# A change to a kernel

A Trainium2 kernel in raw Bass. Each change is traced through the code before it is run; then its result is given, and at the end why.

## The inputs

From the reference program:

~~~python
kernel_name = 'mk_flamingo_gated_d1_seqx_r4_b0d138'
~~~

The reference program's inputs, by name, type and shape:

~~~text
x: float32 [2, 512, 1024]
ctx_4096: float32 [2, 1024, 1024]
g_xattn: float32 [1]
g_ffn: float32 [1]
L0_xattn_x1_scale: float32 [1]
L0_xattn_x1_zp: float32 [1]
L0_xattn_x2_scale: float32 [1]
L0_xattn_x2_zp: float32 [1]
L0_ffn_gate_t: int32 [3584, 1024]
L0_ffn_up_t: int32 [3584, 1024]
L0_ffn_down_t: int32 [1024, 3584]
L0_ffn_gate_s: float32 [3584]
L0_ffn_up_s: float32 [3584]
L0_ffn_down_s: float32 [1024]
~~~

## The kernel

This version passes the check below.

~~~python
from contextlib import ExitStack
import concourse.bass as bass
from concourse import mybir
ALU = mybir.AluOpType
ACT = mybir.ActivationFunctionType
AX = mybir.AxisListType
F32 = mybir.dt.float32
F16 = mybir.dt.float16
I32 = mybir.dt.int32
RMAX = bass.bass_isa.ReduceOp.max
P = 128
HALF = 512
EPS = 1e-5
MAGIC = 1.5 * 2.0 ** 23
QMIN, QMAX, QMID = 0.0, 255.0, 128.0
XSCALE = 1024.0
SEED = float(0x5F3759DF)
def flamingo_block(nc, x, ctx_in, gu_t, down_t, gate_up_s, down_s,
                   scalars, out):
    B, S, H = x.shape
    FT = gu_t.shape[0]
    KT = H // P
    TT = S // P
    NH = H // HALF
    FX = 16
    U = 4
    assert B == 2 and TT == 4 and NH == 2 and S == HALF and FT % U == 0 and FX == TT * U
    N_X = [0, 0]
    N_G0 = N_X[0] + TT
    N_X[1] = N_G0 + FX
    N_G0B = N_X[1] + 1 + TT
    N_D0 = N_G0B + FT - FX
    N_G1 = N_D0 + TT
    N_D1 = N_G1 + FT
    POOL_LO = 2
    POOL_SUM = 4
    N_SUM = KT - POOL_SUM
    A_SLOTS = ((0, 0), (0, 1), (1, 0), (2, 0))
    x_rows = x.rearrange("b (t p) h -> (b t) p h", p=P)
    out_rows = out.rearrange("b (t p) h -> (b t) p h", p=P)
    ctx_rows = ctx_in.rearrange("b (k p) n -> b k p n", p=P)
    with ExitStack() as stack:
        def sb(name, shape, dt):
            return stack.enter_context(nc.sbuf_tensor(name, shape, dt))
        def sem(name):
            return stack.enter_context(nc.semaphore(name))
        ps = stack.enter_context(nc.psum_tensor("ps", [P, 4, 2, HALF], F32))
        ps_all = ps[:, :, :, :].rearrange("p s h n -> p (s h n)")
        ps16 = ps_all.bitcast(F16).rearrange("p (s h n) -> p s h n", s=4, h=2)
        hid = sb("hid", [P, FT, 2, HALF], F16)
        down = sb("down", [P, FT, H], F16)
        ring = sb("ring", [P, 2, 2, KT, P], F16)
        xT = sb("xT", [P, KT, 2, S], F16)
        x1 = sb("x1", [P, B * TT, H], F32)
        gu_stage = sb("gu_stage", [P, 2, 2 * H], I32)
        down_stage = sb("down_stage", [P, H], I32)
        silu = sb("silu", [P, 2, HALF], F32)
        hfull = sb("hfull", [P, 2, HALF], F32)
        down_scale = sb("down_scale", [P, H], F32)
        dtmp = sb("dtmp", [P, 2, HALF], F32)
        q_sum, pool_sum = (dtmp[:, j, :].bitcast(F16) for j in range(2))
        hid_tail = hid[:, FX:FT, :, :].rearrange("p f a n -> p (f a n)")
        q_ctx = hid_tail[:, 0:KT * H].rearrange("p (k n) -> p k n", k=KT)
        aT = hid_tail[:, KT * H:KT * H + KT * S].rearrange("p (k n) -> p k n", k=KT)
        down_head = down[:, 0:FX, :].rearrange("p f n -> p (f n)").bitcast(F32)
        ctx0_stage = down_head.rearrange("p (k n) -> p k n", k=KT)
        down_tail = down[:, FX:FT, :].rearrange("p f n -> p (f n)")
        a_q = down_tail[:, 0:TT * H].rearrange("p (t n) -> p t n", t=TT)
        tail32 = down_tail[:, TT * H:].bitcast(F32).rearrange("p (c n) -> p c n", n=H)
        xq_tmp = tail32[:, 0, :]
        ctx1_stage = tail32[:, 2:4, :]
        xq_tmps0 = [tail32[:, t, :] for t in range(TT)]
        y0 = [ctx0_stage[:, t, :] for t in range(TT)]
        junk = [y0[:2], [tail32[:, 2, :], tail32[:, 3, :]]]
        y_own = silu[:, :, :].rearrange("p a n -> p (a n)")
        hl_own = hfull[:, :, :].rearrange("p a n -> p (a n)").bitcast(F16).rearrange("p (c n) -> p c n", c=2)
        hl0 = [down[:, 2 * (TT + t):2 * (TT + t) + 2, :] for t in range(TT)]
        ident = sb("ident", [P, P], F16)
        ones = sb("ones", [P, P], F16)
        c1_parts = sb("c1_parts", [P, 2, P], F16)
        scal = sb("scal", [P, 6], F32)
        S1, Z1, S2, Z2, GX, GF = (scal[:, j:j + 1] for j in range(6))
        der = sb("der", [P, 20], F32)
        (R1, R2, C1, C2, KC, CC, TX, TF, BND, POW, IPW, DSC, MG, MU, NG, NU, CCK, CC2) = (
            der[:, j:j + 1] for j in range(18))
        mm_in = der[:, 12:14]
        mm_out = sb("mm_out", [P, 2], F32)
        gus = sb("gus", [P, 2, FT], F32)
        gs_eff = sb("gs_eff", [P, FT], F32)
        us_eff = sb("us_eff", [P, FT], F32)
        stats = sb("stats", [P, TT, 2, 6], F32)
        meanvar = sb("meanvar", [P, TT, 2], F32)
        newton = sb("newton", [P, 3, TT], F32)
        ln1 = sb("ln1", [P, TT, 2], F32)
        ln2 = sb("ln2", [P, 3, B * TT], F32)
        x1_sum = sb("x1_sum", [P, B * TT], F32)
        rows = sb("rows", [P, TT], F32)
        rowc = sb("rowc", [P, TT], F32)
        consts_in = sem("consts_in")
        ffn_scale_in = sem("ffn_scale_in")
        x_in = [sem(f"x_in{t}") for t in range(B * TT)]
        x_half_in = sem("x_half_in")
        ctx0_in = [sem(f"ctx0_in{k}") for k in range(KT)]
        ctx1_in = [sem(f"ctx1_in{j}") for j in range(2)]
        gu_in = [sem(f"gu_in{j}") for j in range(2)]
        down_in = sem("down_in")
        out_done = sem("out_done")
        pool_step = sem("pool_step")
        ident_ready = sem("ident_ready")
        scale_max = sem("scale_max")
        dve_step = sem("dve_step")
        act_step = sem("act_step")
        consts_ready = sem("consts_ready")
        tanh_ready = sem("tanh_ready")
        maxes_ready = sem("maxes_ready")
        ln1_ready = sem("ln1_ready")
        xq_normed = sem("xq_normed")
        mean_ready = sem("mean_ready")
        squares_ready = sem("squares_ready")
        xq_affine = sem("xq_affine")
        a_ready = sem("a_ready")
        rows_ready = sem("rows_ready")
        ctx_affine = sem("ctx_affine")
        ctx_affine2 = sem("ctx_affine2")
        rowc_ready = sem("rowc_ready")
        x_ready = sem("x_ready")
        q_ready = sem("q_ready")
        aT_ready = sem("aT_ready")
        ctx_summed = sem("ctx_summed")
        pool_summed = sem("pool_summed")
        column_done = sem("column_done")
        a_turned = sem("a_turned")
        cross_done = sem("cross_done")
        y_ready = sem("y_ready")
        hi_ready = sem("hi_ready")
        lo_ready = sem("lo_ready")
        pool_lo_ready = sem("pool_lo_ready")
        y_turned = sem("y_turned")
        xT_hi = sem("xT_hi")
        xT_lo = sem("xT_lo")
        slot_free = sem("slot_free")
        gate_cast = sem("gate_cast")
        up_cast = sem("up_cast")
        down_cast = sem("down_cast")
        gate_done = sem("gate_done")
        up_done = sem("up_done")
        silu_ready = sem("silu_ready")
        hid_hi = sem("hid_hi")
        hid_lo = sem("hid_lo")
        down_done = sem("down_done")
        out_ready = sem("out_ready")
        block = stack.enter_context(nc.Block())
        @block.sync
        def _(sp):
            sp.dma_start(x1[:, 0, :], x_rows[0]).then_inc(x_in[0], 16)
            sp.dma_start(scal[:, :], scalars.partition_broadcast(P)).then_inc(consts_in, 16)
            for t in range(1, TT - 1):
                sp.dma_start(x1[:, t, :], x_rows[t]).then_inc(x_in[t], 16)
            for n, arrived in enumerate((x_in[TT - 1], x_half_in)):
                cols = slice(n * HALF, (n + 1) * HALF)
                sp.dma_start(x1[:, TT - 1, cols], x_rows[TT - 1][:, cols]).then_inc(arrived, 16)
            for k in range(KT):
                sp.dma_start(ctx0_stage[:, k, :], ctx_rows[0, k]).then_inc(ctx0_in[k], 16)
            sp.dma_start(gus[:, :, :], gate_up_s).then_inc(ffn_scale_in, 16)
            sp.dma_start(down_scale[:, :], down_s.partition_broadcast(P)).then_inc(ffn_scale_in, 16)
            for f in range(2):
                sp.dma_start(gu_stage[:, f, :], gu_t[f]).then_inc(gu_in[f], 16)
            for t in range(TT, 2 * TT):
                sp.dma_start(x1[:, t, :], x_rows[t]).then_inc(x_in[t], 16)
            def load_gu(count, f, j):
                sp.wait_ge(gate_cast, count - 1)
                sp.wait_ge(up_cast, count - 1)
                sp.dma_start(gu_stage[:, j % 2, :], gu_t[f]).then_inc(gu_in[j % 2], 16)
            def load_down(f, first=False):
                if not first:
                    sp.wait_ge(down_cast, f)
                sp.dma_start(down_stage[:, :], down_t[f]).then_inc(down_in, 16)
            def turn_a(i, first):
                for j in range(U):
                    if j < 2:
                        if not first:
                            sp.wait_ge(q_ready, KT + 2 * i + j - 1)
                        else:
                            sp.wait_ge(a_ready, TT)
                        sp.dma_start(ctx1_stage[:, j, :], ctx_rows[1, 2 * i + j]).then_inc(ctx1_in[j], 16)
                    load_down(i * U + j, first=first and j == 0)
                    load_gu(i * U + j + 3, i * U + j + 3, j + 1)
            load_gu(2, 2, 0)
            turn_a(0, True)
            with sp.Fori(1, FX // U) as i:
                turn_a(i, False)
            with sp.Fori(FX // U, FT // U - 1) as i:
                for j in range(U):
                    load_down(i * U + j)
                    load_gu(i * U + j + 3, i * U + j + 3, j + 1)
            for j in range(U):
                f = FT - U + j
                load_down(f)
                load_gu(f + 3, (f + 3) % FT, j + 1)
            with sp.Fori(0, FT // U - 1) as i:
                for j in range(U):
                    load_gu(i * U + j + 3 + FT, i * U + j + 3, j + 1)
            load_gu(2 * FT - 1, FT - 1, 1)
        @block.gpsimd
        def _(pool):
            nc.gpsimd.memset(ident[:, :], 0.0).then_inc(pool_step, 1)
            nc.gpsimd.memset(ones[:, :], 1.0).then_inc(ident_ready, 1)
            pool.wait_ge(pool_step, 1)
            nc.gpsimd.affine_select(out=ident[:, :], in_=ident[:, :], compare_op=ALU.not_equal, fill=1.0,
                                    base=0, pattern=[[-1, P]], channel_multiplier=1).then_inc(ident_ready, 1)
            pool.wait_ge(consts_ready, 1)
            for k in range(1, KT, 2):
                tile = ctx0_stage[:, k, :]
                pool.wait_ge(ctx0_in[k], 16)
                nc.gpsimd.tensor_scalar(tile, tile, R2, Z2, ALU.mult, ALU.add).then_inc(ctx_affine2, 1)
            for k in range(1, POOL_SUM):
                if k > 1:
                    pool.wait_ge(pool_summed, k - 1)
                pool.wait_ge(q_ready, k + 1)
                nc.gpsimd.tensor_tensor(pool_sum, q_ctx[:, 0, :] if k == 1 else pool_sum, q_ctx[:, k, :],
                                        ALU.add).then_inc(pool_summed, 1)
            pool.wait_ge(y_ready, POOL_LO + 1)
            pool.wait_ge(hi_ready, POOL_LO + 1)
            nc.gpsimd.tensor_tensor(hl0[POOL_LO][:, 1, :], y0[POOL_LO], hl0[POOL_LO][:, 0, :],
                                    ALU.subtract).then_inc(pool_lo_ready, 1)
            pool.wait_ge(maxes_ready, 2)
            nc.gpsimd.partition_all_reduce(mm_out[:, :], mm_in, P, RMAX).then_inc(scale_max, 1)
        @block.tensor
        def _(pe):
            def warm_up(n, slot):
                for _ in range(n):
                    pe.matmul(ps[:, slot, 1, 0:P], ones[:, :], ones[:, :], start=True, stop=True)
            def a_transposes(b, t, slot, bank):
                pe.wait_ge(a_ready, b * TT + t + 1)
                for k in range(KT):
                    mm = pe.transpose(ps16[:, slot, bank, k * P:(k + 1) * P],
                                      a_q[:, t, k * P:(k + 1) * P], ident[:, :])
                mm.then_inc(a_turned, 1)
            def cross_k(t, k, last=False):
                for n in range(NH):
                    mm = pe.matmul(ps[:, t, n, :], aT[:, k, t * P:(t + 1) * P],
                                   q_ctx[:, k, n * HALF:(n + 1) * HALF], start=(k == 0), stop=last)
                return mm
            def column_part(slot, alone=False):
                for part in range(2):
                    for n in range(NH):
                        mm = pe.matmul(ps[:, slot, n, :], c1_parts[:, part, :],
                                       q_sum[:, n * HALF:(n + 1) * HALF],
                                       start=(alone and part == 0), stop=(part == 1))
                return mm
            def cross0():
                pe.wait_ge(aT_ready, TT)
                for k in range(KT):
                    pe.wait_ge(q_ready, k + 1)
                    for t in range(TT - 1):
                        cross_k(t, k)
                for k in range(KT // 2):
                    cross_k(TT - 1, k)
                pe.wait_ge(consts_ready, 2)
                pe.wait_ge(ctx_summed, N_SUM)
                for t in range(TT - 1):
                    column_part(t).then_inc(cross_done, 1)
                for k in range(KT // 2, KT):
                    cross_k(TT - 1, k)
                column_part(TT - 1).then_inc(cross_done, 1)
            def cross1():
                pe.wait_ge(slot_free, N_X[1] - 2)
                a_transposes(1, TT - 1, 0, 1)
                pe.wait_ge(q_ready, 2 * KT - 1)
                for t in (1, 0, 2, 3):
                    if t == 0:
                        pe.wait_ge(aT_ready, 2 * TT)
                    pe.wait_ge(slot_free, N_X[1] - 3 + t if t < TT - 1 else N_X[1] + 1)
                    for k in range(KT):
                        if (t, k) == (1, KT - 1):
                            pe.wait_ge(q_ready, 2 * KT)
                        mm = cross_k(t, k, last=(k == KT - 1))
                    if t == 1:
                        pe.wait_ge(ctx_summed, N_SUM + KT)
                        pe.wait_ge(slot_free, N_X[1])
                        column_part(TT - 1, alone=True).then_inc(column_done, 1)
                    else:
                        mm.then_inc(cross_done, 2 if t == 0 else 1)
            def y_transposes(hl, slot):
                for part in range(2):
                    for k in range(KT):
                        mm = pe.transpose(ps16[:, slot, part, k * P:(k + 1) * P],
                                          hl[:, part, k * P:(k + 1) * P], ident[:, :])
                mm.then_inc(y_turned, 1)
            def gate_up_tokens(j, g, cols):
                for k in range(KT):
                    for part in range(2):
                        mm = pe.matmul(ps[:, j, g, cols], ring[:, j % 2, g, k, :], xT[:, k, part, cols],
                                       start=(k == 0 and part == 0), stop=(k == KT - 1 and part == 1))
                return mm
            def gate_up(count, before, j, row=None):
                pe.wait_ge(slot_free, before - 3)
                if row is not None:
                    a_transposes(1, row, j, 1)
                for g, cast, done in ((0, gate_cast, gate_done), (1, up_cast, up_done)):
                    pe.wait_ge(cast, count + 1)
                    if row is not None and g == 1:
                        pe.wait_ge(aT_ready, TT + row + 1)
                    gate_up_tokens(j, g, slice(0, S)).then_inc(done, 1)
            def down_tile(b, t, slot, freed, by_half=False, in_middle=None):
                pe.wait_ge(slot_free, freed)
                order = ([(f, part, n) for n in range(NH) for f in range(FT) for part in range(2)] if by_half
                         else [(f, part, n) for f in range(FT) for part in range(2) for n in range(NH)])
                for at, (f, part, n) in enumerate(order):
                    if (f, part, n) == (FT - 1, 0, 0):
                        pe.wait_ge(hid_lo, (b + 1) * FT)
                        pe.wait_ge(hid_hi, (b + 1) * FT)
                        pe.wait_ge(down_cast, FT)
                    if in_middle and (f, part, n) == (FT // 2, 0, 0):
                        in_middle()
                    mm = pe.matmul(ps[:, slot, n, :], hid[:, f, part, bass.ts(t, P)],
                                   down[:, f, n * HALF:(n + 1) * HALF],
                                   start=(f == 0 and part == 0), stop=(f == FT - 1 and part == 1))
                    if f == FT - 1 and part == 1:
                        mm.then_inc(down_done, 1)
            pe.wait_ge(ident_ready, 2)
            pe.wait_ge(x_half_in, 16)
            warm_up(64, TT - 1)
            pe.wait_ge(xq_normed, 1)
            warm_up(60, TT - 1)
            for t, (slot, bank) in enumerate(A_SLOTS):
                a_transposes(0, t, slot, bank)
                if t % 2:
                    warm_up(14, TT - 1)
            cross0()
            pe.wait_ge(slot_free, N_X[0] + 1)
            warm_up(70, 0)
            pe.wait_ge(squares_ready, TT)
            warm_up(60, 0)
            pe.wait_ge(y_ready, 1)
            warm_up(30, 0)
            def first_half(f):
                pe.wait_ge(xT_lo, TT // 2)
                pe.wait_ge(xT_hi, TT // 2)
                pe.wait_ge(gate_cast, f + 1)
                pe.wait_ge(up_cast, f + 1)
                for g in range(2):
                    gate_up_tokens(f, g, slice(0, S // 2))
            def turn_y0(t):
                pe.wait_ge(slot_free, N_X[0] + t + 1)
                if t == POOL_LO:
                    pe.wait_ge(pool_lo_ready, 1)
                else:
                    pe.wait_ge(lo_ready, t + 1 if t < POOL_LO else t)
                y_transposes(hl0[t], t)
            turn_y0(0)
            turn_y0(1)
            first_half(0)
            turn_y0(2)
            turn_y0(3)
            first_half(1)
            pe.wait_ge(xT_lo, TT)
            pe.wait_ge(xT_hi, TT)
            for f in range(2):
                for g, done in ((0, gate_done), (1, up_done)):
                    gate_up_tokens(f, g, slice(S // 2, S)).then_inc(done, 1)
            for f in range(2, U):
                gate_up(f, N_G0 + f, f)
            with pe.Fori(1, FX // U) as i:
                for j in range(U):
                    gate_up(i * U + j, N_G0 + i * U + j, j, row=i - 1 if j == 0 else None)
            cross1()
            with pe.Fori(FX // U, FT // U) as i:
                for j in range(U):
                    gate_up(i * U + j, N_G0B - FX + i * U + j, j)
            pe.wait_ge(hid_lo, FT - 1)
            pe.wait_ge(hid_hi, FT - 1)
            pe.wait_ge(down_cast, FT - 1)
            with pe.Fori(0, TT // 2) as i:
                for j in range(2):
                    def turn_y1():
                        pe.wait_ge(lo_ready, TT + 2 * i + j)
                        pe.wait_ge(xT_hi, 2 * i + j + TT - 1)
                        pe.wait_ge(xT_lo, 2 * i + j + TT - 1)
                        pe.wait_ge(slot_free, N_D0)
                        y_transposes(hl_own, 2 * j + 1)
                    down_tile(0, i * 2 + j, 2 * j, N_D0 + 2 * i + j - 1, in_middle=turn_y1)
            pe.wait_ge(slot_free, N_G1 - 1)
            pe.wait_ge(xT_lo, 2 * TT)
            pe.wait_ge(xT_hi, 2 * TT)
            with pe.Fori(0, FT // U) as i:
                for j in range(U):
                    if j == 2:
                        pe.wait_ge(slot_free, N_G1)
                    gate_up(FT + i * U + j, N_G1 + i * U + j, j)
            pe.wait_ge(hid_lo, 2 * FT - 1)
            pe.wait_ge(hid_hi, 2 * FT - 1)
            with pe.Fori(0, TT - 1) as t:
                down_tile(1, t, t, N_D1 + t - 3)
            down_tile(1, TT - 1, TT - 1, N_D1 + TT - 4, by_half=True)
        @block.scalar
        def _(act):
            def affine(dst, src, scale, bias):
                return nc.scalar.activation(dst, src, ACT.Identity, scale=scale, bias=bias)
            def rows_affine(b, t, tmp):
                act.wait_ge(xq_normed, b * TT + t + 1)
                affine(tmp, tmp, R1, Z1).then_inc(xq_affine, 1)
            def row_sums(b, t, tmp):
                act.wait_ge(a_ready, b * TT + t + 1)
                if not (isinstance(t, int) and b * TT + t == 0):
                    act.wait_ge(rows_ready, b * TT + t)
                nc.scalar.activation(tmp, a_q[:, t, :], ACT.Copy,
                                     accum_out=rows[:, t:t + 1] if isinstance(t, int) else rows[:, bass.ds(t, 1)]
                                     ).then_inc(rows_ready, 1)
            def ctx_aff(stage):
                affine(stage, stage, R2, Z2).then_inc(ctx_affine, 1)
            def row_part(b):
                act.wait_ge(rows_ready, (b + 1) * TT)
                affine(rowc[:, :], rows[:, :], CC2, CCK).then_inc(rowc_ready, 1)
                act.wait_ge(rowc_ready, b + 1)
                for t in range(TT):
                    row = x1[:, b * TT + t, :]
                    nc.scalar.activation(row, row, ACT.Identity, bias=rowc[:, t:t + 1]).then_inc(x_ready, 1)
            def squares(b):
                for t in range(TT):
                    T = b * TT + t
                    act.wait_ge(mean_ready, T + 1)
                    if t >= 2:
                        act.wait_ge(squares_ready, T - 1)
                    nc.scalar.activation(junk[b][t % 2], x1[:, T, :], ACT.Square, bias=ln2[:, 0, T:T + 1],
                                         accum_out=ln2[:, 1, T:T + 1]).then_inc(squares_ready, 1)
            def aT_copy(b, t, slot, bank):
                act.wait_ge(a_turned, b * TT + t + 1)
                nc.scalar.copy(aT[:, :, bass.ts(t, P)],
                               ps16[:, slot, bank, :].rearrange("p (k m) -> p k m", k=KT)).then_inc(aT_ready, 1)
            def high_part(n, y, hl):
                act.wait_ge(y_ready, n + 1)
                nc.scalar.copy(hl[:, 0, :], y).then_inc(hi_ready, 1)
            def xT_copy(n, t, slot):
                act.wait_ge(y_turned, n + 1)
                nc.scalar.copy(xT[:, :, 0, bass.ts(t, P)],
                               ps16[:, slot, 0, :].rearrange("p (k m) -> p k m", k=KT)).then_inc(xT_hi, 1)
            def store_row(t):
                for n in range(NH):
                    act.wait_ge(out_ready, NH * t + n + 1)
                    act.dma_start(out_rows[t][:, n * HALF:(n + 1) * HALF],
                                  x1[:, t, n * HALF:(n + 1) * HALF]).then_inc(out_done, 16)
            def cast_gate(count, j):
                act.wait_ge(gu_in[j % 2], 16 * (count // 2 + 1) if isinstance(count, int)
                            else (count - j % 2) * 8 + 16)
                nc.scalar.copy(ring[:, j % 2, 0, :, :].rearrange("p k m -> p (k m)"),
                               gu_stage[:, j % 2, 0:H]).then_inc(gate_cast, 1)
            def hidden_step(count, f, before, j, cast=True, before_hi=None):
                act.wait_ge(gate_done, count + 1)
                act.wait_ge(slot_free, before - 1)
                nc.scalar.activation(silu[:, j % 2, :], ps[:, j, 0, :], ACT.Silu,
                                     scale=gs_eff[:, bass.ds(f, 1)]).then_inc(silu_ready, 1)
                if cast:
                    cast_gate(count + 2, j)
                if before_hi:
                    before_hi()
                act.wait_ge(slot_free, before + 1)
                nc.scalar.copy(hid[:, f, 0, :], hfull[:, j % 2, :]).then_inc(hid_hi, 1)
            act.wait_ge(consts_in, 16)
            nc.scalar.activation(der[:, 6:8], scal[:, 4:6], ACT.Tanh).then_inc(tanh_ready, 1)
            act.wait_ge(consts_ready, 1)
            def ctx0_affine(k):
                act.wait_ge(ctx0_in[k], 16)
                ctx_aff(ctx0_stage[:, k, :])
            ctx0_affine(0)
            ctx0_affine(2)
            for t in range(TT):
                rows_affine(0, t, xq_tmps0[t])
            for t, (slot, bank) in enumerate(A_SLOTS):
                aT_copy(0, t, slot, bank)
            ctx0_affine(4)
            ctx0_affine(6)
            for t in range(TT):
                row_sums(0, t, xq_tmp)
            row_part(0)
            for f in range(2):
                cast_gate(f, f)
                nc.scalar.copy(ring[:, f, 1, :, :].rearrange("p k m -> p (k m)"),
                               gu_stage[:, f, H:2 * H]).then_inc(up_cast, 1)
            squares(0)
            for t in range(TT - 1):
                high_part(t, y0[t], hl0[t])
            for t in range(2):
                xT_copy(t, t, t)
            high_part(TT - 1, y0[TT - 1], hl0[TT - 1])
            for t in range(2, TT):
                xT_copy(t, t, t)
            act.wait_ge(consts_ready, 3)
            with act.Fori(0, FX // U) as i:
                for j in range(U):
                    hidden_step(i * U + j, i * U + j, N_G0 + i * U + j, j,
                                before_hi=(lambda: aT_copy(1, i, 0, 1)) if j == U - 1 else None)
                    if j == 0:
                        rows_affine(1, i, xq_tmp)
                    if j == 2:
                        row_sums(1, i, xq_tmp)
                    if j < 2:
                        act.wait_ge(ctx1_in[j], (i + 1) * 16)
                        ctx_aff(ctx1_stage[:, j, :])
            row_part(1)
            squares(1)
            with act.Fori(FX // U, FT // U) as i:
                for j in range(U):
                    hidden_step(i * U + j, i * U + j, N_G0B - FX + i * U + j, j)
            with act.Fori(0, TT // 2) as i:
                for j in range(2):
                    t = i * 2 + j
                    act.wait_ge(y_turned, t + TT)
                    high_part(t + TT, y_own, hl_own)
                    xT_copy(t + TT, t, 2 * j + 1)
                    store_row(t)
            with act.Fori(0, FT // U - 1) as i:
                for j in range(U):
                    hidden_step(FT + i * U + j, i * U + j, N_G1 + i * U + j, j)
            for j in range(U):
                f = FT - U + j
                hidden_step(FT + f, f, N_G1 + f, j, cast=j < U - 2)
            with act.Fori(TT, 2 * TT) as t:
                store_row(t)
            act.wait_ge(out_done, 16 * NH * B * TT)
        @block.vector
        def _(dve):
            chain = [0]
            def link(ins, base=None):
                chain[0] += 1
                ins.then_inc(dve_step, 1)
                dve.wait_ge(dve_step, chain[0] if base is None else base + chain[0])
            def step(ins):
                chain[0] += 1
                ins.then_inc(dve_step, 1)
            def settle():
                dve.wait_ge(dve_step, chain[0])
            V = nc.vector
            def inv_std(var, y):
                h = newton[:, 2, :]
                link(V.tensor_scalar(y.bitcast(I32), var.bitcast(I32), 1, None, ALU.logical_shift_right))
                link(V.tensor_scalar(y.bitcast(I32), y.bitcast(I32), -1.0, SEED, ALU.mult, ALU.add))
                for _ in range(3):
                    link(V.scalar_tensor_tensor(h, y, -0.5, y, ALU.mult, ALU.mult))
                    link(V.tensor_tensor(h, h, var, ALU.mult))
                    link(V.scalar_tensor_tensor(y, h, 1.5, y, ALU.add, ALU.mult))
            def row_stats(b, t):
                dve.wait_ge(x_in[b * TT + t], 16)
                V.bn_stats(stats[:, t, 0, :], x1[:, b * TT + t, 0:HALF])
                if (b, t) == (0, TT - 1):
                    dve.wait_ge(x_half_in, 16)
                step(V.bn_stats(stats[:, t, 1, :], x1[:, b * TT + t, HALF:H]))
            def first_stats():
                settle()
                for t in range(TT):
                    step(V.bn_aggr(meanvar[:, t, :], stats[:, t, :, :].rearrange("p a s -> p (a s)")))
                settle()
                link(V.tensor_scalar(newton[:, 0, :], meanvar[:, :, 1], EPS, None, ALU.add))
                inv_std(newton[:, 0, :], newton[:, 1, :])
                V.tensor_copy(ln1[:, :, 0], meanvar[:, :, 0])
                link(V.tensor_copy(ln1[:, :, 1], newton[:, 1, :]))
            def first_norm(b, t, tmp):
                V.tensor_scalar(tmp, x1[:, t + b * TT, :], ln1[:, t, 0:1], ln1[:, t, 1:2],
                                ALU.subtract, ALU.mult).then_inc(xq_normed, 1)
            def to_integers(tmp, dst, done):
                V.tensor_scalar(dst, tmp, MAGIC, -(MAGIC + QMID), ALU.add, ALU.add).then_inc(done, 1)
            def quantise(tmp, dst, done, base=None):
                link(V.tensor_scalar(tmp, tmp, QMIN, QMAX, ALU.max, ALU.min), base)
                to_integers(tmp, dst, done)
            def quantise_two(tmps, dsts, done):
                for tmp in tmps:
                    step(V.tensor_scalar(tmp, tmp, QMIN, QMAX, ALU.max, ALU.min))
                for j in range(2):
                    dve.wait_ge(dve_step, chain[0] - 1 + j)
                    to_integers(tmps[j], dsts[j], done)
            def add_ctx(n, a, b):
                V.tensor_tensor(q_sum, a, b, ALU.add).then_inc(ctx_summed, 1)
                dve.wait_ge(ctx_summed, n + 1)
            def residual(b):
                if b == 1:
                    dve.wait_ge(column_done, 1)
                    for t in range(TT):
                        dve.wait_ge(x_ready, TT + t + 1)
                        column = V.scalar_tensor_tensor(
                            x1[:, TT + t, :], ps[:, TT - 1, :, :].rearrange("p a n -> p (a n)"), CC,
                            x1[:, TT + t, :], ALU.mult, ALU.add)
                    column.then_inc(slot_free, 1)
                    dve.wait_ge(slot_free, N_X[1] + 1)
                for t in range(TT):
                    T = b * TT + t
                    dve.wait_ge(x_ready, T + 1)
                    dve.wait_ge(cross_done, T + 1)
                    V.scalar_tensor_tensor(x1[:, T, :], ps[:, t, :, :].rearrange("p a n -> p (a n)"), CC,
                                           x1[:, T, :], ALU.mult, ALU.add,
                                           accum_out=x1_sum[:, T:T + 1]).then_inc(slot_free, 1)
                    dve.wait_ge(slot_free, N_X[b] + b + 1 + t)
                    V.tensor_scalar(ln2[:, 0, T:T + 1], x1_sum[:, T:T + 1], -1.0 / H, None,
                                    ALU.mult).then_inc(mean_ready, 1)
                dve.wait_ge(squares_ready, (b + 1) * TT)
                mine = slice(b * TT, (b + 1) * TT)
                link(V.tensor_scalar(newton[:, 0, :], ln2[:, 1, mine], 1.0 / H, EPS, ALU.mult, ALU.add))
                inv_std(newton[:, 0, :], newton[:, 1, :])
                link(V.tensor_scalar(ln2[:, 2, mine], newton[:, 1, :], XSCALE, None, ALU.mult))
            def second_norm(n, y):
                V.tensor_scalar(y, x1[:, n, :], ln2[:, 0, bass.ds(n, 1)], ln2[:, 2, bass.ds(n, 1)],
                                ALU.add, ALU.mult).then_inc(y_ready, 1)
            def low_part(n, y, hl):
                dve.wait_ge(y_ready, n + 1)
                dve.wait_ge(hi_ready, n + 1)
                V.tensor_tensor(hl[:, 1, :], y, hl[:, 0, :], ALU.subtract).then_inc(lo_ready, 1)
            def xT_copy(n, t, slot):
                dve.wait_ge(y_turned, n + 1)
                V.tensor_copy(xT[:, :, 1, bass.ts(t, P)],
                              ps16[:, slot, 1, :].rearrange("p (k m) -> p k m", k=KT)).then_inc(xT_lo, 1)
            def cast_up(count, j):
                dve.wait_ge(gu_in[j % 2], 16 * (count // 2 + 1) if isinstance(count, int)
                            else (count - j % 2) * 8 + 16)
                V.tensor_copy(ring[:, j % 2, 1, :, :].rearrange("p k m -> p (k m)"),
                              gu_stage[:, j % 2, H:2 * H]).then_inc(up_cast, 1)
            def cast_down(f):
                dve.wait_ge(down_in, f * 16 + 16)
                V.tensor_copy(down[:, f, :], down_stage[:, :]).then_inc(down_cast, 1)
            def hidden_step(count, f, before, j, cast=True):
                dve.wait_ge(up_done, count + 1)
                dve.wait_ge(silu_ready, count + 1)
                V.scalar_tensor_tensor(hfull[:, j % 2, :], ps[:, j, 1, :], us_eff[:, bass.ds(f, 1)],
                                       silu[:, j % 2, :], ALU.mult, ALU.mult).then_inc(slot_free, 1)
                if cast:
                    cast_up(count + 2, j)
                dve.wait_ge(slot_free, before + 1)
                dve.wait_ge(hid_hi, count + 1)
                V.tensor_tensor(hid[:, f, 1, :], hfull[:, j % 2, :], hid[:, f, 0, :],
                                ALU.subtract).then_inc(hid_lo, 1)
            def finish(b, t, slot, base):
                for n in range(NH):
                    T, cols = t + b * TT, slice(n * HALF, (n + 1) * HALF)
                    dve.wait_ge(down_done, NH * T + n + 1)
                    ins = V.tensor_tensor(dtmp[:, n, :], ps[:, slot, n, :], down_scale[:, cols], ALU.mult)
                    if n == 0:
                        link(ins, base)
                    else:
                        ins.then_inc(slot_free, 1)
                        dve.wait_ge(slot_free, (N_D0 if b == 0 else N_D1) + t + 1)
                    V.tensor_tensor(x1[:, T, cols], dtmp[:, n, :], x1[:, T, cols], ALU.add).then_inc(out_ready, 1)
                dve.wait_ge(out_ready, NH * T + NH)
            dve.wait_ge(consts_in, 16)
            V.reciprocal(R1, S1)
            V.reciprocal(R2, S2)
            V.tensor_scalar(C1, Z1, -1.0, QMID, ALU.mult, ALU.add)
            link(V.tensor_scalar(C2, Z2, -1.0, QMID, ALU.mult, ALU.add))
            V.scalar_tensor_tensor(KC, C1, float(H), C2, ALU.mult, ALU.mult)
            dve.wait_ge(tanh_ready, 1)
            link(V.scalar_tensor_tensor(CC, TX, S1, S2, ALU.mult, ALU.mult))
            V.tensor_scalar(CC2, C2, CC, None, ALU.mult)
            V.tensor_scalar(CCK, KC, CC, None, ALU.mult).then_inc(consts_ready, 1)
            dve.wait_ge(ident_ready, 2)
            link(V.tensor_scalar(c1_parts[:, 0, :], ones[:, :], C1, None, ALU.mult))
            V.scalar_tensor_tensor(c1_parts[:, 1, :], ones[:, :], C1, c1_parts[:, 0, :], ALU.mult,
                                   ALU.subtract).then_inc(consts_ready, 1)
            for t in range(TT):
                row_stats(0, t)
            first_stats()
            for t in range(TT):
                first_norm(0, t, xq_tmps0[t])
            for t in range(0, TT, 2):
                dve.wait_ge(xq_affine, t + 2)
                quantise_two(xq_tmps0[t:t + 2], [a_q[:, t + j, :] for j in range(2)], a_ready)
            for k in range(0, KT, 2):
                dve.wait_ge(ctx_affine, k // 2 + 1)
                dve.wait_ge(ctx_affine2, k // 2 + 1)
                quantise_two([ctx0_stage[:, k + j, :] for j in range(2)], [q_ctx[:, k + j, :] for j in range(2)],
                             q_ready)
            dve.wait_ge(q_ready, KT)
            for n in range(N_SUM - 1):
                add_ctx(n, q_ctx[:, POOL_SUM, :] if n == 0 else q_sum, q_ctx[:, POOL_SUM + n + 1, :])
            dve.wait_ge(pool_summed, POOL_SUM - 1)
            add_ctx(N_SUM - 1, q_sum, pool_sum)
            residual(0)
            second_norm(0, y0[0])
            second_norm(1, y0[1])
            second_norm(2, y0[2])
            low_part(0, y0[0], hl0[0])
            low_part(1, y0[1], hl0[1])
            second_norm(3, y0[3])
            xT_copy(0, 0, 0)
            xT_copy(1, 1, 1)
            dve.wait_ge(ffn_scale_in, 16 * 2)
            V.tensor_reduce(MG, gus[:, 0, :], AX.X, ALU.max)
            V.tensor_reduce(MU, gus[:, 1, :], AX.X, ALU.max)
            V.tensor_reduce(NG, gus[:, 0, :], AX.X, ALU.min)
            link(V.tensor_reduce(NU, gus[:, 1, :], AX.X, ALU.min))
            V.scalar_tensor_tensor(MG, NG, -1.0, MG, ALU.mult, ALU.max).then_inc(maxes_ready, 1)
            V.scalar_tensor_tensor(MU, NU, -1.0, MU, ALU.mult, ALU.max).then_inc(maxes_ready, 1)
            V.tensor_scalar(gs_eff[:, :], gus[:, 0, :], 1.0 / XSCALE, None, ALU.mult).then_inc(consts_ready, 1)
            low_part(3, y0[3], hl0[3])
            dve.wait_ge(scale_max, 1)
            link(V.scalar_tensor_tensor(BND, mm_out[:, 0:1], float(H) * H, mm_out[:, 1:2], ALU.mult, ALU.mult))
            link(V.tensor_scalar(BND, BND, 1e-30, None, ALU.max))
            link(V.tensor_scalar(IPW.bitcast(I32), BND.bitcast(I32), 0x7F800000, None, ALU.bitwise_and))
            link(V.reciprocal(POW, IPW))
            V.tensor_scalar(POW, POW, 2.0 ** 14, None, ALU.mult)
            link(V.tensor_scalar(IPW, IPW, 2.0 ** -14, None, ALU.mult))
            V.tensor_scalar(us_eff[:, :], gus[:, 1, :], POW, 1.0 / XSCALE, ALU.mult, ALU.mult)
            link(V.tensor_scalar(DSC, TF, IPW, None, ALU.mult))
            link(V.tensor_scalar(down_scale[:, :], down_scale[:, :], DSC, None, ALU.mult))
            link(V.memset(q_sum, 0.0))
            row_stats(1, 0)
            xT_copy(2, 2, 2)
            xT_copy(3, 3, 3)
            for t in range(1, TT):
                row_stats(1, t)
            first_stats()
            base, chain[0] = chain[0], 0
            PER = 3
            with dve.Fori(0, FX // U) as i:
                for j in range(U):
                    hidden_step(i * U + j, i * U + j, N_G0 + i * U + j, j)
                    cast_down(i * U + j)
                    if j == 0:
                        dve.wait_ge(rows_ready, i + TT)
                        first_norm(1, i, xq_tmp)
                    if j == 1:
                        dve.wait_ge(xq_affine, i + TT + 1)
                        quantise(xq_tmp, a_q[:, i, :], a_ready, i * PER + base)
                    if j in (1, 2):
                        k = 2 * i + j - 1
                        dve.wait_ge(ctx_affine, k + KT // 2 + 1)
                        quantise(ctx1_stage[:, j - 1, :], q_ctx[:, k, :], q_ready, i * PER + base)
                        dve.wait_ge(q_ready, k + KT + 1)
                        add_ctx(k + N_SUM, q_sum, q_ctx[:, k, :])
            assert chain[0] == PER, chain[0]
            chain[0] = base + (FX // U) * PER
            residual(1)
            with dve.Fori(FX // U, FT // U) as i:
                for j in range(U):
                    hidden_step(i * U + j, i * U + j, N_G0B - FX + i * U + j, j)
                    cast_down(i * U + j)
            base, chain[0] = chain[0], 0
            with dve.Fori(0, TT // 2) as i:
                for j in range(2):
                    t = i * 2 + j
                    dve.wait_ge(lo_ready, t + TT - 1)
                    dve.wait_ge(hi_ready, t + TT)
                    if j == 0:
                        dve.wait_ge(hid_hi, FT)
                        dve.wait_ge(hid_lo, FT)
                    second_norm(t + TT, y_own)
                    low_part(t + TT, y_own, hl_own)
                    xT_copy(t + TT, t, 2 * j + 1)
                    finish(0, t, 2 * j, base + 2 * i)
            base, chain[0] = base + TT, 0
            with dve.Fori(0, FT // U - 1) as i:
                for j in range(U):
                    hidden_step(FT + i * U + j, i * U + j, N_G1 + i * U + j, j)
            for j in range(U):
                f = FT - U + j
                hidden_step(FT + f, f, N_G1 + f, j, cast=j < U - 2)
            with dve.Fori(0, TT) as t:
                finish(1, t, t, base + t)
def kernel(**inputs):
    import numpy as np
    import concourse.bacc as bacc
    from concourse.bass_utils import run_bass_kernel_spmd
    P = 128
    get = {k: np.asarray(v) for k, v in inputs.items()}
    gate_t, up_t, down_t = (get[f"L0_ffn_{n}_t"] for n in ("gate", "up", "down"))
    FF, H = gate_t.shape
    FT, KT = FF // P, H // P
    def by_tile(w):
        return w.reshape(FT, P, KT, P).transpose(0, 3, 2, 1).reshape(FT, P, 1, KT * P)
    arrays = {
        "x": get["x"],
        "ctx": get["ctx_4096"],
        "gate_up": np.concatenate([by_tile(gate_t), by_tile(up_t)], axis=2).reshape(FT, P, 2 * KT * P),
        "down": down_t.T.reshape(FT, P, H),
        "gate_up_s": np.stack([get[f"L0_ffn_{n}_s"].reshape(FT, P).T for n in ("gate", "up")], axis=1),
        "down_s": get["L0_ffn_down_s"],
        "scalars": np.concatenate([get[n] for n in (
            "L0_xattn_x1_scale", "L0_xattn_x1_zp", "L0_xattn_x2_scale", "L0_xattn_x2_zp", "g_xattn", "g_ffn")]),
    }
    arrays = {k: np.ascontiguousarray(v) for k, v in arrays.items()}
    nc = bacc.Bacc("TRN2", target_bir_lowering=False, num_devices=1)
    args = [nc.dram_tensor(f"in_{k}", v.shape, mybir.dt.from_np(v.dtype), kind="ExternalInput").ap()
            for k, v in arrays.items()]
    out = nc.dram_tensor("out", arrays["x"].shape, F32, kind="ExternalOutput").ap()
    flamingo_block(nc, *args, out)
    return run_bass_kernel_spmd(nc, [{f"in_{k}": v for k, v in arrays.items()}], core_ids=[0]).results[0]["out"]
~~~

## The check

Each version is built for the chip and then run in the instruction-level simulator with its race detector on. The run must end, and the outputs must be finite and agree with the reference within bounds. A version can fail by a data race, a semaphore race, a deadlock, NaN or inf, wrong values, a read of memory that it has not written, or a refusal by the build. The simulator fills memory that was never written with NaN and refuses most reads of bytes that still belong to an earlier tile.

## Change 1, to the kernel above

~~~diff
--- before.py
+++ after.py
@@ -71,7 +71,7 @@
         ctx1_stage = tail32[:, 2:4, :]
         xq_tmps0 = [tail32[:, t, :] for t in range(TT)]
         y0 = [ctx0_stage[:, t, :] for t in range(TT)]
-        junk = [y0[:2], [tail32[:, 2, :], tail32[:, 3, :]]]
+        junk = [y0, [tail32[:, 2, :], tail32[:, 3, :]]]
         y_own = silu[:, :, :].rearrange("p a n -> p (a n)")
         hl_own = hfull[:, :, :].rearrange("p a n -> p (a n)").bitcast(F16).rearrange("p (c n) -> p c n", c=2)
         hl0 = [down[:, 2 * (TT + t):2 * (TT + t) + 2, :] for t in range(TT)]
@@ -254,13 +254,11 @@
                     pe.wait_ge(q_ready, k + 1)
                     for t in range(TT - 1):
                         cross_k(t, k)
-                for k in range(KT // 2):
-                    cross_k(TT - 1, k)
                 pe.wait_ge(consts_ready, 2)
                 pe.wait_ge(ctx_summed, N_SUM)
                 for t in range(TT - 1):
                     column_part(t).then_inc(cross_done, 1)
-                for k in range(KT // 2, KT):
+                for k in range(KT):
                     cross_k(TT - 1, k)
                 column_part(TT - 1).then_inc(cross_done, 1)
             def cross1():
@@ -329,9 +327,7 @@
                     warm_up(14, TT - 1)
             cross0()
             pe.wait_ge(slot_free, N_X[0] + 1)
-            warm_up(70, 0)
-            pe.wait_ge(squares_ready, TT)
-            warm_up(60, 0)
+            warm_up(50, 0)
             pe.wait_ge(y_ready, 1)
             warm_up(30, 0)
             def first_half(f):
@@ -351,9 +347,9 @@
             turn_y0(0)
             turn_y0(1)
             first_half(0)
+            first_half(1)
             turn_y0(2)
             turn_y0(3)
-            first_half(1)
             pe.wait_ge(xT_lo, TT)
             pe.wait_ge(xT_hi, TT)
             for f in range(2):
@@ -420,9 +416,9 @@
                 for t in range(TT):
                     T = b * TT + t
                     act.wait_ge(mean_ready, T + 1)
-                    if t >= 2:
+                    if t >= len(junk[b]):
                         act.wait_ge(squares_ready, T - 1)
-                    nc.scalar.activation(junk[b][t % 2], x1[:, T, :], ACT.Square, bias=ln2[:, 0, T:T + 1],
+                    nc.scalar.activation(junk[b][t % len(junk[b])], x1[:, T, :], ACT.Square, bias=ln2[:, 0, T:T + 1],
                                          accum_out=ln2[:, 1, T:T + 1]).then_inc(squares_ready, 1)
             def aT_copy(b, t, slot, bank):
                 act.wait_ge(a_turned, b * TT + t + 1)
@@ -478,13 +474,11 @@
                 nc.scalar.copy(ring[:, f, 1, :, :].rearrange("p k m -> p (k m)"),
                                gu_stage[:, f, H:2 * H]).then_inc(up_cast, 1)
             squares(0)
-            for t in range(TT - 1):
-                high_part(t, y0[t], hl0[t])
-            for t in range(2):
-                xT_copy(t, t, t)
-            high_part(TT - 1, y0[TT - 1], hl0[TT - 1])
-            for t in range(2, TT):
-                xT_copy(t, t, t)
+            for first in range(0, TT, 2):
+                for t in range(first, first + 2):
+                    high_part(t, y0[t], hl0[t])
+                for t in range(first, first + 2):
+                    xT_copy(t, t, t)
             act.wait_ge(consts_ready, 3)
             with act.Fori(0, FX // U) as i:
                 for j in range(U):
@@ -531,8 +525,8 @@
             def settle():
                 dve.wait_ge(dve_step, chain[0])
             V = nc.vector
-            def inv_std(var, y):
-                h = newton[:, 2, :]
+            def inv_std(cols):
+                var, y, h = (newton[:, j, cols] for j in range(3))
                 link(V.tensor_scalar(y.bitcast(I32), var.bitcast(I32), 1, None, ALU.logical_shift_right))
                 link(V.tensor_scalar(y.bitcast(I32), y.bitcast(I32), -1.0, SEED, ALU.mult, ALU.add))
                 for _ in range(3):
@@ -551,7 +545,7 @@
                     step(V.bn_aggr(meanvar[:, t, :], stats[:, t, :, :].rearrange("p a s -> p (a s)")))
                 settle()
                 link(V.tensor_scalar(newton[:, 0, :], meanvar[:, :, 1], EPS, None, ALU.add))
-                inv_std(newton[:, 0, :], newton[:, 1, :])
+                inv_std(slice(0, TT))
                 V.tensor_copy(ln1[:, :, 0], meanvar[:, :, 0])
                 link(V.tensor_copy(ln1[:, :, 1], newton[:, 1, :]))
             def first_norm(b, t, tmp):
@@ -571,31 +565,31 @@
             def add_ctx(n, a, b):
                 V.tensor_tensor(q_sum, a, b, ALU.add).then_inc(ctx_summed, 1)
                 dve.wait_ge(ctx_summed, n + 1)
-            def residual(b):
-                if b == 1:
-                    dve.wait_ge(column_done, 1)
-                    for t in range(TT):
-                        dve.wait_ge(x_ready, TT + t + 1)
-                        column = V.scalar_tensor_tensor(
-                            x1[:, TT + t, :], ps[:, TT - 1, :, :].rearrange("p a n -> p (a n)"), CC,
-                            x1[:, TT + t, :], ALU.mult, ALU.add)
-                    column.then_inc(slot_free, 1)
-                    dve.wait_ge(slot_free, N_X[1] + 1)
+            def residual(b, t):
+                T = b * TT + t
+                dve.wait_ge(x_ready, T + 1)
+                dve.wait_ge(cross_done, T + 1)
+                V.scalar_tensor_tensor(x1[:, T, :], ps[:, t, :, :].rearrange("p a n -> p (a n)"), CC,
+                                       x1[:, T, :], ALU.mult, ALU.add,
+                                       accum_out=x1_sum[:, T:T + 1]).then_inc(slot_free, 1)
+                dve.wait_ge(slot_free, N_X[b] + b + 1 + t)
+                V.tensor_scalar(ln2[:, 0, T:T + 1], x1_sum[:, T:T + 1], -1.0 / H, None,
+                                ALU.mult).then_inc(mean_ready, 1)
+            def column_residual():
+                dve.wait_ge(column_done, 1)
                 for t in range(TT):
-                    T = b * TT + t
-                    dve.wait_ge(x_ready, T + 1)
-                    dve.wait_ge(cross_done, T + 1)
-                    V.scalar_tensor_tensor(x1[:, T, :], ps[:, t, :, :].rearrange("p a n -> p (a n)"), CC,
-                                           x1[:, T, :], ALU.mult, ALU.add,
-                                           accum_out=x1_sum[:, T:T + 1]).then_inc(slot_free, 1)
-                    dve.wait_ge(slot_free, N_X[b] + b + 1 + t)
-                    V.tensor_scalar(ln2[:, 0, T:T + 1], x1_sum[:, T:T + 1], -1.0 / H, None,
-                                    ALU.mult).then_inc(mean_ready, 1)
-                dve.wait_ge(squares_ready, (b + 1) * TT)
-                mine = slice(b * TT, (b + 1) * TT)
-                link(V.tensor_scalar(newton[:, 0, :], ln2[:, 1, mine], 1.0 / H, EPS, ALU.mult, ALU.add))
-                inv_std(newton[:, 0, :], newton[:, 1, :])
-                link(V.tensor_scalar(ln2[:, 2, mine], newton[:, 1, :], XSCALE, None, ALU.mult))
+                    dve.wait_ge(x_ready, TT + t + 1)
+                    column = V.scalar_tensor_tensor(
+                        x1[:, TT + t, :], ps[:, TT - 1, :, :].rearrange("p a n -> p (a n)"), CC,
+                        x1[:, TT + t, :], ALU.mult, ALU.add)
+                column.then_inc(slot_free, 1)
+                dve.wait_ge(slot_free, N_X[1] + 1)
+            def second_stats(b, first, end):
+                cols, mine = slice(first, end), slice(b * TT + first, b * TT + end)
+                dve.wait_ge(squares_ready, b * TT + end)
+                link(V.tensor_scalar(newton[:, 0, cols], ln2[:, 1, mine], 1.0 / H, EPS, ALU.mult, ALU.add))
+                inv_std(cols)
+                link(V.tensor_scalar(ln2[:, 2, mine], newton[:, 1, cols], XSCALE, None, ALU.mult))
             def second_norm(n, y):
                 V.tensor_scalar(y, x1[:, n, :], ln2[:, 0, bass.ds(n, 1)], ln2[:, 2, bass.ds(n, 1)],
                                 ALU.add, ALU.mult).then_inc(y_ready, 1)
@@ -670,15 +664,19 @@
                 add_ctx(n, q_ctx[:, POOL_SUM, :] if n == 0 else q_sum, q_ctx[:, POOL_SUM + n + 1, :])
             dve.wait_ge(pool_summed, POOL_SUM - 1)
             add_ctx(N_SUM - 1, q_sum, pool_sum)
-            residual(0)
+            for t in range(TT - 1):
+                residual(0, t)
+            second_stats(0, 0, 2)
+            residual(0, TT - 1)
             second_norm(0, y0[0])
             second_norm(1, y0[1])
-            second_norm(2, y0[2])
             low_part(0, y0[0], hl0[0])
             low_part(1, y0[1], hl0[1])
-            second_norm(3, y0[3])
             xT_copy(0, 0, 0)
             xT_copy(1, 1, 1)
+            second_stats(0, 2, TT)
+            second_norm(2, y0[2])
+            second_norm(3, y0[3])
             dve.wait_ge(ffn_scale_in, 16 * 2)
             V.tensor_reduce(MG, gus[:, 0, :], AX.X, ALU.max)
             V.tensor_reduce(MU, gus[:, 1, :], AX.X, ALU.max)
@@ -725,7 +723,10 @@
                         add_ctx(k + N_SUM, q_sum, q_ctx[:, k, :])
             assert chain[0] == PER, chain[0]
             chain[0] = base + (FX // U) * PER
-            residual(1)
+            column_residual()
+            for t in range(TT):
+                residual(1, t)
+            second_stats(1, 0, TT)
             with dve.Fori(FX // U, FT // U) as i:
                 for j in range(U):
                     hidden_step(i * U + j, i * U + j, N_G0B - FX + i * U + j, j)
~~~

### Trace

1. The hunks, in order.
 - `junk`: for b=0 the list grows from `y0[:2]` to `y0`, four f32 rows inside `down_head`.
 - `cross0`: all eight `cross_k(TT - 1, k)` now follow the column parts of slots 0..2. PSUM slot 3, `cross_done`.
 - PE warm-up: `warm_up(70, 0)`, `wait_ge(squares_ready, TT)` and `warm_up(60, 0)` become `warm_up(50, 0)`. Slot 0 bank 1.
 - PE: `first_half(1)` moves ahead of `turn_y0(2)`. Slots 1, 2, 3.
 - ACT `squares`: guard and index use `len(junk[b])`.
 - ACT: high parts and `xT_copy` go in pairs.
 - `inv_std(cols)`: works on columns of `newton`; `first_stats` passes `slice(0, TT)`.
 - `residual` splits into `residual(b, t)`, `column_residual` and `second_stats(b, first, end)`.
 - DVE main order for b=0 is interleaved; b=1 calls the pieces in the old order.

2. Layout of `y0`. A `down` row is 1024 f16 = 2048 B; a `ctx0_stage` row is 4096 B, so row k covers `down` rows 2k, 2k+1. `y0[0..3]` are `down` rows 0..7. `hl0[t]` is rows 8+2t, 9+2t, that is rows 8..15. The two do not overlap. The new junk rows are `ctx0_stage` rows 2 and 3.
 Can squares t=2 overwrite a context row still in use? The last reader of rows 2, 3 is `to_integers` on DVE, which increments `q_ready`. DVE passes `dve.wait_ge(q_ready, KT)` before any `residual`, and ACT needs `mean_ready` from `residual`. Ordered.

3. Squares by hand, b=0: t=0 waits `mean_ready` 1 and writes `y0[0]`; t=1 writes `y0[1]`; t=2 waits 3 and writes `y0[2]`; t=3 waits 4 and writes `y0[3]`. With length 4 the guard never fires, and no row repeats. For b=1 the length is 2, so t=2 waits `squares_ready` 5 and t=3 waits 6, as before the diff.
 Does `second_norm(0, y0[0])` now collide with running squares? DVE reaches it after `dve.wait_ge(squares_ready, b * TT + end)` = 2, so t=0 and t=1 have completed (ACT is the only incrementer, and the Trainium skill calls its queue strict FIFO). Squares t=2, 3 may still run, but they write rows 2, 3. With the old two-row junk this would have collided; the junk hunk removes that. `second_norm(2)` and `(3)` follow the wait for 4.

4. Reads of statistics. `second_stats(0, 0, 2)` reads `ln2[:, 1, 0:2]` after 2 squares; ACT may be writing column 2, other bytes. It writes `newton[:, :, 0:2]` and `ln2[:, 2, 0:2]`. `second_stats(0, 2, 4)` does columns 2:4 after 4 squares.
 Same-engine visibility matters: the DVE drain does not make a read-after-write safe (the Trainium skill, VectorE page). `second_norm(0)` reads `ln2[:, 2, 0]`, behind a `link`. It also reads `ln2[:, 0, 0]`, written with `mean_ready`; ACT waited for that value before the square that gave `squares_ready`, so the wait covers it. For n=2, 3 the wait of 4 covers `mean_ready` 4. `x1` rows are covered by `slot_free` waits inside `residual`: 1, 2, 3, 4. Every read is behind a wait.

5. `inv_std(cols)`: `newton[:, j, cols]` yields three [P, n] views; `bitcast(I32)` keeps the 4-byte size and start. Each operation is still a `link`. The first `first_stats` covers all four columns and reads `newton[:, 1, :]` after them. The extra `second_stats` adds links to `chain[0]`, and the later `base, chain[0] = chain[0], 0` takes the new total. `PER` counts only inside the Fori and stays 3. `dve_step` has only DVE increments, so the counts match.

6. `cross0`. Per slot: slots 0..2 accumulate k=0..7, then their column parts. Slot 3 now does k=0 with `start`, through k=7, then its column part. No other group is open in its banks, since warm-ups on slot 3 ended earlier in PE order. `cross_done` reaches 1, 2, 3 from slots 0..2, then 4. DVE may read slots 0..2 while PE writes slot 3: different banks. `q_ctx`, `aT` and `q_sum` are read later than before, but DVE waits `cross_done` 4 in `residual(0, 3)` before it clears `q_sum`, and the batch-1 writes come later still.

7. The PE warm-up. `slot_free` 1 means `residual(0, 0)` has read slot 0, so 50 writes to slot 0 bank 1 meet no reader. The removed `squares_ready` wait: does something on PE depend on it? PE never touches `ln2` or junk; `turn_y0(t)` waits `slot_free` t+1 and the low part. Slot 1 needs `slot_free` 2, slot 2 needs 3, slot 3 needs 4. Nothing was leaning on the removed wait.

8. `first_half(1)` early. It waits `xT_lo` 2, `xT_hi` 2, `gate_cast` 2 and `up_cast` 2. Both engines' copies of slots 0 and 1 are done at 2, so writing slot 1 columns 0:256 is free, and `xT` columns 0:256 are filled. The casts of f=0, 1 come before `squares(0)` on ACT. The second-half `start` in the same bank clears bits, not data, and the first-half group is finished. `turn_y0(2)` and `turn_y0(3)` write other slots.

9. Does the new order lock? DVE: residual 0, 1, 2, wait squares 2. ACT: row part, casts, squares 0 and 1 need `mean_ready` 2, already given; squares 2 needs 3, given. DVE then does residual(0, 3), which needs `cross_done` 4, and PE does not wait for DVE beyond `ctx_summed`. `mean_ready` 4 lets squares 3 go.
 DVE second_norm 0, 1, giving `y_ready` 2; ACT high 0, 1, `hi_ready` 2; DVE low 0, 1, `lo_ready` 2. PE turns 0 and 1, `y_turned` 2. ACT and DVE copy both, `xT_hi` = `xT_lo` = 2. PE runs both first halves.
 DVE needs squares 4: done before ACT's first high part. It gives `y_ready` 4; ACT high 2 gives `hi_ready` 3, which with `y_ready` 3 releases the pool's low part; high 3 gives `hi_ready` 4. PE `turn_y0(2)` needs `pool_lo_ready` 1; ACT copy 2 needs `y_turned` 3. DVE `low_part(3)` gives `lo_ready` 3, releasing `turn_y0(3)`.
 DVE next waits `scale_max`: the pool has passed its low part and gets `maxes_ready` 2. No cycle. `consts_ready` 3 for ACT comes before `low_part(3)`.

10. Later overwriting of `y0` and `hl0` by `cast_down`. DVE has waited `y_turned` 4 by then; PE waited `lo_ready` and `pool_lo_ready`, which follow all low parts, and those follow the high parts. The pool's read of `y0[2]` is covered through `turn_y0(2)`. Ring slots are recast only after `gate_done` and `up_done`, raised by the second halves, after both first halves in PE order.

11. Batch 1: `column_residual` leaves `slot_free` at N_X[1]+1; `residual(1, t)` waits N_X[1]+2+t, the same arithmetic; `second_stats(1, 0, TT)` waits 8 and uses columns 4:8 of `ln2`. Equal to the old body.

12. Weighing. Arithmetic is unchanged, only split by columns; no new space is taken. The riskiest new access is `second_norm(0, y0[0])` while squares 2 and 3 run, closed by four junk rows plus `dve.wait_ge(squares_ready, b * TT + end)`. The pairing of high parts with copies was walked without a cycle. The forecast is a pass.

Verdict before the run: it passes the check (chance of passing: 93 in 100).

### Result

The version passed the check.

## Why change 1 passed

A near version failed with a data race:

~~~text
RaceCondition: Single-core race (core 0)
WRITE(down) without proper synchronization with prior op WRITE(down) which is Activation instruction #29, but this WRITE is only synchronized with Activation instructions through #28.
Prior Instruction I-3282 : ACT Activation wait:S[squares_ready]>=1 out=[dt.float32@down_set:[[14336, 128], [1, 1024]], dt.float32@ln2_set+10:[[24, 128], [1, 1]]] in=[dt.float32@x1_set+2048:[[8192, 128], [1, 1024]], dt.float32@ln2_set+2:[[24, 128], [1, 1]], 1, 0] func=ActivationFunctionType.Square  update:S[squares_ready]++1
[cut]
~~~

From that version to this one:

~~~diff
--- before.py
+++ after.py
@@ -72,5 +72,5 @@
         xq_tmps0 = [tail32[:, t, :] for t in range(TT)]
         y0 = [ctx0_stage[:, t, :] for t in range(TT)]
-        junk = [y0[:2], [tail32[:, 2, :], tail32[:, 3, :]]]
+        junk = [y0, [tail32[:, 2, :], tail32[:, 3, :]]]
         y_own = silu[:, :, :].rearrange("p a n -> p (a n)")
         hl_own = hfull[:, :, :].rearrange("p a n -> p (a n)").bitcast(F16).rearrange("p (c n) -> p c n", c=2)
@@ -417,7 +417,7 @@
                     T = b * TT + t
                     act.wait_ge(mean_ready, T + 1)
-                    if t >= 2:
+                    if t >= len(junk[b]):
                         act.wait_ge(squares_ready, T - 1)
-                    nc.scalar.activation(junk[b][t % 2], x1[:, T, :], ACT.Square, bias=ln2[:, 0, T:T + 1],
+                    nc.scalar.activation(junk[b][t % len(junk[b])], x1[:, T, :], ACT.Square, bias=ln2[:, 0, T:T + 1],
                                          accum_out=ln2[:, 1, T:T + 1]).then_inc(squares_ready, 1)
             def aT_copy(b, t, slot, bank):
~~~

The weak point is the early `second_norm(0, y0[0])`. DVE now reaches it after `second_stats(0, 0, 2)`, whose wait `dve.wait_ge(squares_ready, b * TT + end)` is for 2, so the squares of t=2 and t=3 may still be running on ACT.

The near version has the same early start but `y0[:2]` as junk, so t=2 writes `junk[b][t % 2]`, which is `y0[0]`. The message fits: I-3282 waits `S[squares_ready]>=1` (T - 1 with T = 2), reads `x1_set+2048` (row 2), accumulates into `ln2_set+10` (8 + 2) and writes `down_set` with no offset, the start of `y0[0]`. The refused write is ordered only through Activation #28, likely the t=1 square. The message does not name that write; `second_norm(0, y0[0])` is the likely one.

With `junk = [y0, ...]` and `t % len(junk[b])`, t=2 and t=3 write `y0[2]` and `y0[3]`. Those rows are rewritten only after `second_stats(0, 2, TT)` waits for 4. The kernel before the change could use two rows because `residual(b)` waited for all TT squares before any `second_norm`.

The deciding rule, that overlapping writes by two engines need a completed wait between them, comes from the message; the skill's overview also calls unsynchronised access a real hazard.

On a chip. No chip run of this version is shown, and a pass in the simulator leaves that open.

The trace in hindsight. Step 3 decided it: it placed squares 2 and 3 beside `second_norm(0, y0[0])`, found four distinct rows, and said the old two-row junk "would have collided"; the near version's race bears that out. Recounted and correct: `down` rows 0..7 against 8..15, b=1 waits of 5 and 6, `slot_free` waits 1 to 4, `cross_done` 4, and the `y_turned`, `lo_ready` and `xT_lo` counts. The pass settles, for the simulator, the early `first_half(1)`, the dropped `squares_ready` wait on PE and the order walked in step 9. No step rested on left-out lines.

To carry over. When a wait for all items is split so that a consumer starts after the first few, check which scratch buffers the remaining items still write, and whether the consumer's output shares those bytes.
